# A change to a kernel

A Trainium2 kernel in Tile for eight cores. Each change is traced through the code before it is run; then its result is given, and at the end why.

## The inputs

From the reference program:

~~~python
kernel_name = 'mk_seq_preln_d1_jaxref_r8_ea5418'
~~~

The reference program's inputs, by name, type and shape, before any split over the cores:

~~~text
L0_attn_x: bfloat16 [2, 1024, 256]
L0_attn_W_K: bfloat16 [16, 128, 256]
L0_attn_W_Q: bfloat16 [16, 128, 256]
L0_attn_W_V: bfloat16 [16, 128, 256]
L0_attn_W_O: bfloat16 [256, 2048]
L0_ffn_router_weight: bfloat16 [32, 256]
L0_ffn_e_score_correction_bias: bfloat16 [32]
L0_ffn_gate_proj: bfloat16 [32, 128, 256]
L0_ffn_up_proj: bfloat16 [32, 128, 256]
L0_ffn_down_proj: bfloat16 [32, 256, 128]
L0_ffn_shared_gate: bfloat16 [256, 256]
L0_ffn_shared_up: bfloat16 [256, 256]
L0_ffn_shared_down: bfloat16 [256, 256]
~~~

## The kernel

This version passes the check below. Lines that stand in the diff are not repeated here, as marked.

~~~python
# ... lines 1 to 15 stand in the diff
    nc = tc.nc
    x = ins["L0_attn_x"].rearrange("b t d -> (b t) d")
    out = outs[0].rearrange("b t d -> (b t) d")
    wq = ins["L0_attn_W_Q"].rearrange("h i d -> (h i) d")
    wk = ins["L0_attn_W_K"].rearrange("h i d -> (h i) d")
    wv = ins["L0_attn_W_V"].rearrange("h i d -> (h i) d")
    wo = ins["L0_attn_W_O"]
    rw = ins["L0_ffn_router_weight"]
    rb = ins["L0_ffn_e_score_correction_bias"]
    wg = ins["L0_ffn_gate_proj"].rearrange("e i d -> (e i) d")
# ... lines 26 to 45 stand in the diff
            return t
# ... lines 47 to 337 stand in the diff
~~~

## The check

Each version is built for the chip and then run in the instruction-level simulator with its race detector on. The run must end, and the outputs must be finite and agree with the reference within bounds. A version can fail by a data race, a semaphore race, a deadlock, NaN or inf, wrong values, a read of memory that it has not written, or a refusal by the build. The simulator fills memory that was never written with NaN and refuses most reads of bytes that still belong to an earlier tile. Tile gives a tile its slot at its first write; tiles of one tag take their slots in the order in which the code first writes them, while other ready work may be reordered; a deadlock over slots is found when the kernel is built. The race detector takes semaphore waits and drains, with what follows from them, as order. Queue order serves between TensorE's matmuls and transposes, except in the row-tile case below; on another engine it does not order a compute instruction's write after an earlier compute instruction's read, whatever the distance. It also counts as data races, when nothing orders them, two engines on one PSUM bank and 32-partition quadrant, reads included; two matmuls from different row tiles of one tiling mode into one bank and quadrant; and two Pool instructions in which different Q7 cores both read or both write the same 16 partitions, the cores being counted from each operand's start partition. A wait on an engine's compute instruction covers its earlier compute instructions. Most reads of SBUF or PSUM bytes last written under another tensor's name are refused, padding included.

## Change 1, to the kernel above

~~~diff
--- before.py
+++ after.py
@@ -1,15 +1,17 @@
 import concourse.bass as bass
 from concourse import mybir
 from concourse.masks import make_identity
+from contextlib import ExitStack
 BF = mybir.dt.bfloat16
 F32 = mybir.dt.float32
 FH = mybir.dt.float16
-SHIFT = -3.0
 ALU = mybir.AluOpType
 ACTF = mybir.ActivationFunctionType
 AX = mybir.AxisListType
+ENG = mybir.EngineType
 RG = [list(range(8))]
 SCALE = 128 ** -0.5
+SHIFT = -3.0
 def input_shard_spec():
     return {}
 def kernel(tc, ins, outs):
@@ -26,20 +28,22 @@
     wu = ins["L0_ffn_up_proj"].rearrange("e i d -> (e i) d")
     wd = ins["L0_ffn_down_proj"].rearrange("e h i -> (e h) i")
     sg, su, sd = ins["L0_ffn_shared_gate"], ins["L0_ffn_shared_up"], ins["L0_ffn_shared_down"]
+    V, A, G, PE = nc.vector, nc.scalar, nc.gpsimd, nc.tensor
     pid = nc.sync.partition_id()
-    gpid = nc.gpsimd.partition_id()
-    from contextlib import ExitStack
     with ExitStack() as ctx:
         cp = ctx.enter_context(tc.sbuf_pool(name="cp", bufs=1))
-        wk2 = ctx.enter_context(tc.sbuf_pool(name="wk2", bufs=2))
+        w2 = ctx.enter_context(tc.sbuf_pool(name="w2", bufs=2))
+        hp = ctx.enter_context(tc.sbuf_pool(name="hp", bufs=4))
         dr = ctx.enter_context(tc.tile_pool(name="dr", bufs=1, space=bass.MemoryType.DRAM))
-        pm = ctx.enter_context(tc.psum_pool(name="pm", bufs=2))
+        pS = ctx.enter_context(tc.psum_pool(name="pS", bufs=3))
+        pZ = ctx.enter_context(tc.psum_pool(name="pZ", bufs=3))
+        pM = ctx.enter_context(tc.psum_pool(name="pM", bufs=2))
+        ctx.enter_context(tc.manual_schedule(engines={ENG.PE, ENG.Activation, ENG.DVE, ENG.Pool, ENG.SP}))
         xs = []
         for c in range(4):
             t = cp.tile([128, 4, 256], BF, name=f"x{c}")
-            nc.scalar.dma_start(out=t[:], in_=x[c * 512:(c + 1) * 512, :].rearrange("(j p) d -> p j d", p=128))
+            A.dma_start(out=t[:], in_=x[c * 512:(c + 1) * 512, :].rearrange("(j p) d -> p j d", p=128))
             xs.append(t)
-        wT = {}
         def loadT(name, src, rows, cols):
             t = cp.tile([128, cols // 128, rows], BF, name=name)
             nc.sync.dma_start_transpose(out=t[:], in_=src)
@@ -47,291 +51,393 @@
         wqT = loadT("wqT", wq[bass.ds(pid * 256, 256), :], 256, 256)
         wkT = loadT("wkT", wk[bass.ds(pid * 256, 256), :], 256, 256)
         wvT = loadT("wvT", wv[bass.ds(pid * 256, 256), :], 256, 256)
+        woT = loadT("woT", wo[:, bass.ds(pid * 256, 256)], 256, 256)
         mine = cp.tile([128, 3072], BF, name="mine")
         nc.sync.dma_start_transpose(out=mine[:, 0:1024].rearrange("p (a r) -> p a r", a=2), in_=wg[bass.ds(pid * 512, 512), :])
         nc.sync.dma_start_transpose(out=mine[:, 1024:2048].rearrange("p (a r) -> p a r", a=2), in_=wu[bass.ds(pid * 512, 512), :])
         nc.sync.dma_start_transpose(out=mine[:, 2048:3072].rearrange("p (a r) -> p a r", a=1), in_=wd[bass.ds(pid * 1024, 1024), :])
-        woT = loadT("woT", wo[:, bass.ds(pid * 256, 256)], 256, 256)
-        rwT = loadT("rwT", rw[:, :], 32, 256)
-        sgT = loadT("sgT", sg[:, :], 256, 256)
-        suT = loadT("suT", su[:, :], 256, 256)
-        sdT = loadT("sdT", sd[:, :], 256, 256)
         xo = cp.tile([128, 2, 256], BF, name="xo")
         xv = x.rearrange("(T cc rp) d -> cc rp T d", T=2, cc=2)
         for cc in range(2):
-            nc.gpsimd.dma_start(out=xo[cc * 64:(cc + 1) * 64, :, :], in_=xv[cc][bass.ds(gpid * 64, 64), :, :])
+            nc.sync.dma_start(out=xo[cc * 64:(cc + 1) * 64, :, :], in_=xv[cc][bass.ds(pid * 64, 64), :, :])
         bias = cp.tile([128, 32], BF, name="bias")
-        nc.gpsimd.dma_start(out=bias[:], in_=rb.rearrange("(o e) -> o e", o=1).broadcast_to([128, 32]))
+        nc.sync.dma_start(out=bias[:], in_=rb.rearrange("(o e) -> o e", o=1).broadcast_to([128, 32]))
+        shn = []
+        for nm, src in (("sgn", sg), ("sun", su), ("sdn", sd)):
+            t = cp.tile([128, 2, 256], BF, name=nm)
+            A.dma_start(out=t[:], in_=src.rearrange("(a p) d -> p a d", p=128))
+            shn.append(t)
+        rwn = cp.tile([32, 256], BF, name="rwn")
+        A.dma_start(out=rwn[:], in_=rw[:, :])
+        identh = cp.tile([128, 128], FH, name="identh")
+        make_identity(nc, identh[:])
+        mhalf = cp.tile([128, 4], F32, name="mhalf")
+        G.memset(mhalf[:], -0.5)
+        shift = cp.tile([128, 1], F32, name="shift")
+        G.memset(shift[:], SHIFT)
         ident = cp.tile([128, 128], BF, name="ident")
         make_identity(nc, ident[:])
-        identh = cp.tile([128, 128], FH, name="identh")
-        make_identity(nc, identh[:])
-        identf = cp.tile([128, 128], F32, name="identf")
-        make_identity(nc, identf[:])
-        shift = cp.tile([128, 1], F32, name="shift")
-        nc.gpsimd.memset(shift[:], SHIFT)
-        mhalf = cp.tile([128, 4], F32, name="mhalf")
-        nc.gpsimd.memset(mhalf[:], -0.5)
         vx = []
         for c in range(4):
             t = cp.tile([128, 4, 2, 129], FH, name=f"vx{c}")
-            nc.gpsimd.memset(t[:, :, :, 128:129], 1.0)
+            G.memset(t[:, :, :, 128:129], 1.0)
             vx.append(t)
-        gall = cp.tile([128, 8, 3072], BF, name="gall")
-        with tc.collective(replica_groups=RG, shared_outs=[gall[:]], sems=1, stream="w") as cc_:
-            (recv,) = cc_.sems
-            inc = cc_.remote_dma_broadcast_einops(gall[:], mine[:], remote_sem=recv, repeat="R p f -> S p R f")
-            cc_.wait_inc(recv, inc, acquire=[gall[:]])
-        xT, qT, kT = [], [], []
-        def ln_chunk(c, ps):
-            st = wk2.tile([128, 4, 6], F32, name="st")
-            mv = wk2.tile([128, 4, 2], F32, name="mv")
-            ve = wk2.tile([128, 4], F32, name="ve")
-            rs = wk2.tile([128, 4], F32, name="rs")
-            xn = wk2.tile([128, 4, 256], FH, name="xn")
+        identf = cp.tile([128, 128], F32, name="identf")
+        tri = cp.tile([128, 8, 8], F32, name="tri")
+        rwf = cp.tile([128, 2, 32], F32, name="rwf")
+        biasf = cp.tile([128, 32], F32, name="biasf")
+        rall = cp.tile([128, 32], F32, name="rall")
+        def late_consts():
+            make_identity(nc, identf[:])
+            G.memset(tri[:], 1.0)
+            G.affine_select(out=tri[:], in_=tri[:], compare_op=ALU.is_gt, fill=0.0, base=0,
+                            pattern=[[1, 8], [-1, 8]], channel_multiplier=0)
+            G.tensor_copy(biasf[:], bias[:])
+        xT = [cp.tile([128, 2, 512], FH, name=f"xT{c}") for c in range(4)]
+        qT = [cp.tile([128, 2, 512], FH, name=f"qT{c}") for c in range(4)]
+        kT = [cp.tile([128, 2, 512], FH, name=f"kT{c}") for c in range(4)]
+        lnst = {}
+        def ln_stats(c):
+            st = w2.tile([128, 4, 6], F32, name="st")
+            mv = w2.tile([128, 4, 2], F32, name="mv")
+            ve = w2.tile([128, 4], F32, name="ve")
+            rs = w2.tile([128, 4], F32, name="rs")
             for j in range(4):
-                nc.vector.bn_stats(out=st[:, j, :], in_=xs[c][:, j, :])
+                V.bn_stats(out=st[:, j, :], in_=xs[c][:, j, :])
             for j in range(4):
-                nc.vector.bn_aggr(out=mv[:, j, :], in_=st[:, j, :])
-            nc.vector.tensor_scalar_add(ve[:], mv[:, :, 1], 1e-5)
-            nc.gpsimd.tensor_tensor(out=rs[:], in0=ve[:], in1=mhalf[:], op=ALU.pow)
+                V.bn_aggr(out=mv[:, j, :], in_=st[:, j, :])
+            V.tensor_scalar_add(ve[:], mv[:, :, 1], 1e-5)
+            G.tensor_tensor(out=rs[:], in0=ve[:], in1=mhalf[:], op=ALU.pow)
+            lnst[c] = (mv, rs)
+        def ln_apply(c):
+            mv, rs = lnst[c]
+            xn = w2.tile([128, 4, 256], FH, name="xn")
             for j in range(4):
-                nc.vector.tensor_scalar(out=xn[:, j, :], in0=xs[c][:, j, :], scalar1=mv[:, j, 0:1], scalar2=rs[:, j:j + 1],
-                                        op0=ALU.subtract, op1=ALU.mult)
-            t = cp.tile([128, 2, 512], FH, name=f"xT{c}")
-            p = pm.tile([128, 2, 512], FH, name="m")
+                V.tensor_scalar(out=xn[:, j, :], in0=xs[c][:, j, :], scalar1=mv[:, j, 0:1], scalar2=rs[:, j:j + 1],
+                                op0=ALU.subtract, op1=ALU.mult)
+            p = pM.tile([128, 2, 512], FH, name="m")
             for j in range(4):
                 for kb in range(2):
-                    nc.tensor.transpose(p[:, kb, j * 128:(j + 1) * 128], xn[:, j, kb * 128:(kb + 1) * 128], identh[:])
-            nc.vector.tensor_copy(t[:], p[:])
-            xT.append(t)
-        def qkv_chunk(c, ps):
-            for w, lst, nm, eng in ((wqT, qT, "q", "a"), (wkT, kT, "k", "v")):
-                p = ps.tile([128, 2, 512], F32, name="S")
+                    PE.transpose(p[:, kb, j * 128:(j + 1) * 128], xn[:, j, kb * 128:(kb + 1) * 128], identh[:])
+            V.tensor_copy(xT[c][:], p[:])
+        def qkv_unit(c, u):
+            p = pS.tile([128, 512], F32, name="S")
+            if u < 4:
+                w, dst = ((wqT, qT), (wkT, kT))[u // 2]
+                h = u % 2
+                for kb in range(2):
+                    PE.matmul(p[:], lhsT=w[:, kb, h * 128:(h + 1) * 128], rhs=xT[c][:, kb, :], start=kb == 0, stop=kb == 1)
+                A.copy(dst[c][:, h, :], p[:])
+            else:
+                for jj in range(2):
+                    j = (u - 4) * 2 + jj
+                    for kb in range(2):
+                        PE.matmul(p[:, jj * 256:(jj + 1) * 256], lhsT=xT[c][:, kb, j * 128:(j + 1) * 128], rhs=wvT[:, kb, :],
+                                  start=kb == 0, stop=kb == 1)
+                V.tensor_copy(vx[c][:, (u - 4) * 2:(u - 3) * 2, :, 0:128], p[:].rearrange("p (j h e) -> p j h e", j=2, h=2))
+        shT = []
+        def shared_T(i):
+            p = pM.tile([128, 2, 256], BF, name="m")
+            for a in range(2):
+                for kb in range(2):
+                    PE.transpose(p[:, kb, a * 128:(a + 1) * 128], shn[i][:, a, kb * 128:(kb + 1) * 128], ident[:])
+            t = cp.tile([128, 2, 256], BF, name=f"shT{i}")
+            A.copy(t[:], p[:])
+            shT.append(t)
+        def router_T():
+            p = pM.tile([128, 2, 32], BF, name="m")
+            for kb in range(2):
+                PE.transpose(p[:, kb, :], rwn[:, kb * 128:(kb + 1) * 128], ident[0:32, 0:32])
+            A.copy(rwf[:], p[:])
+        def s_step(c, h, u):
+            s = pS.tile([128, 512], F32, name="S")
+            e = hp.tile([128, 512], FH, name="P")
+            P = []
+            off = 0
+            if u < 0:
+                kbs = [(c - 1, u + 4)]
+            else:
+                kbs = [(c, 0)] if u == 0 else [(c, 1)] if u == 1 else [(c, 2), (c, 3)]
+            for kc, kb in kbs:
+                q0 = kb if kc == c else 0
+                n = 512 - q0 * 128
+                PE.matmul(s[:, off:off + n], lhsT=kT[kc][:, h, kb * 128:(kb + 1) * 128], rhs=qT[c][:, h, q0 * 128:],
+                          start=True, stop=True)
+                P.append((e, off, kc, kb, q0))
+                off += n
+            A.activation(out=e[:, 0:off], in_=s[:, 0:off], func=ACTF.Exp, scale=SCALE, bias=shift[:])
+            if u == 2:
+                dv = e[:, 0:512].rearrange("p (a b) -> p a b", a=2)[:, :, 0:128]
+                G.affine_select(out=dv, in_=dv, compare_op=ALU.is_ge, fill=0.0, base=0,
+                                pattern=[[0, 2], [1, 128]], channel_multiplier=-1)
+            elif u >= 0:
+                dv = e[:, 0:128]
+                G.affine_select(out=dv, in_=dv, compare_op=ALU.is_ge, fill=0.0, base=0,
+                                pattern=[[1, 128]], channel_multiplier=-1)
+            return P
+        zst = {}
+        def av_step(c, h, P):
+            for e, off, kc, kb, q0 in P:
+                for qt in range(q0, 4):
+                    b = qt // 2
+                    first = (c, h, b) not in zst
+                    if first:
+                        zst[(c, h, b)] = pZ.tile([128, 2, 129], F32, name="z")
+                    z = zst[(c, h, b)]
+                    PE.matmul(z[:, qt % 2, :], lhsT=e[:, off + (qt - q0) * 128:off + (qt - q0 + 1) * 128],
+                              rhs=vx[kc][:, kb, h, :], start=first, stop=(kc == c and kb == qt), skip_group_check=True)
+        zsb = {}
+        def z_evac(c, h, b):
+            z = zst.pop((c, h, b))
+            i = (c * 2 + h) * 4 + b * 2
+            r = rall[:, i:i + 2].unsqueeze(2)
+            V.reciprocal(r, z[:, :, 128:129])
+            zs = w2.tile([128, 2, 128], FH, name=f"zs{b}")
+            V.tensor_tensor(out=zs[:], in0=z[:, :, 0:128], in1=r.to_broadcast([128, 2, 128]), op=ALU.mult)
+            zsb[(c, h, b)] = zs
+        zTs = {}
+        def z_tr(c, h):
+            p = pM.tile([128, 512], FH, name="m")
+            for qt in range(4):
+                PE.transpose(p[:, qt * 128:(qt + 1) * 128], zsb[(c, h, qt // 2)][:, qt % 2, :], identh[:])
+            zT = w2.tile([128, 512], FH, name=f"zT{h}")
+            V.tensor_copy(zT[:], p[:])
+            zTs[(c, h)] = zT
+        parts = [cp.tile([128, 4, 256], FH, name=f"part{c}") for c in range(4)]
+        def oproj(c, hf):
+            p = pS.tile([128, 512], F32, name="S")
+            for q in range(2):
+                qt = hf * 2 + q
                 for h in range(2):
-                    for kb in range(2):
-                        nc.tensor.matmul(p[:, h, :], lhsT=w[:, kb, h * 128:(h + 1) * 128], rhs=xT[c][:, kb, :],
-                                         start=kb == 0, stop=kb == 1)
-                t = cp.tile([128, 2, 512], FH, name=f"{nm}T{c}")
-                if eng == "a":
-                    nc.scalar.copy(t[:], p[:])
-                else:
-                    nc.vector.tensor_copy(t[:], p[:])
-                lst.append(t)
-            p = ps.tile([128, 4, 256], F32, name="S")
-            for j in range(4):
-                for kb in range(2):
-                    nc.tensor.matmul(p[:, j, :], lhsT=xT[c][:, kb, j * 128:(j + 1) * 128], rhs=wvT[:, kb, :],
-                                     start=kb == 0, stop=kb == 1)
-            nc.vector.tensor_copy(vx[c][:, :, :, 0:128], p[:].rearrange("p j (h e) -> p j h e", h=2))
-        def attn_chunk(c, ps, pz, pp):
-            zTs = []
-            for h in range(2):
-                P = []
-                if c % 2:
-                    for pr in range(2):
-                        s = ps.tile([128, 2, 512], F32, name="S")
-                        for i in range(2):
-                            kb = pr * 2 + i
-                            nc.tensor.matmul(s[:, i, :], lhsT=kT[c - 1][:, h, kb * 128:(kb + 1) * 128], rhs=qT[c][:, h, :],
-                                             start=True, stop=True)
-                        e = pp.tile([128, 1024], FH, name=f"P{pr}")
-                        nc.scalar.activation(out=e[:], in_=s[:].rearrange("p a b -> p (a b)"), func=ACTF.Exp, scale=SCALE, bias=shift[:])
-                        P += [(e, 0, c - 1, pr * 2, 0), (e, 512, c - 1, pr * 2 + 1, 0)]
-                for pr in range(2):
-                    s = ps.tile([128, 1024], F32, name="S")
-                    off = 0
-                    e = pp.tile([128, 1024], FH, name=f"D{pr}")
-                    for i in range(2):
-                        kb = pr * 2 + i
-                        n = 512 - kb * 128
-                        nc.tensor.matmul(s[:, off:off + n], lhsT=kT[c][:, h, kb * 128:(kb + 1) * 128], rhs=qT[c][:, h, kb * 128:],
-                                         start=True, stop=True)
-                        P.append((e, off, c, kb, kb))
-                        off += n
-                    nc.scalar.activation(out=e[:, 0:off], in_=s[:, 0:off], func=ACTF.Exp, scale=SCALE, bias=shift[:])
-                    step = 512 - pr * 256
-                    dv = e[:, 0:2 * step].rearrange("p (a b) -> p a b", a=2)[:, :, 0:128]
-                    nc.gpsimd.affine_select(out=dv, in_=dv, compare_op=ALU.is_ge, fill=0.0, base=0,
-                                            pattern=[[0, 2], [1, 128]], channel_multiplier=-1)
-                z = pz.tile([128, 2, 512], F32, name="z")
-                seen = set()
-                for n, (e, off, kc, kb, q0) in enumerate(P):
-                    for qt in range(q0, 4):
-                        b = qt // 2
-                        o = (qt % 2) * 129
-                        nc.tensor.matmul(z[:, b, o:o + 129], lhsT=e[:, off + (qt - q0) * 128:off + (qt - q0 + 1) * 128],
-                                         rhs=vx[kc][:, kb, h, :], start=b not in seen, stop=(kc == c and kb == qt),
-                                         skip_group_check=True)
-                        seen.add(b)
-                zv = z[:, :, 0:258].rearrange("p b (q e) -> p b q e", q=2)
-                r = wk2.tile([128, 2, 2, 1], F32, name="r")
-                nc.vector.reciprocal(r[:], zv[:, :, :, 128:129])
-                zs = wk2.tile([128, 4, 128], FH, name="zs")
-                nc.vector.tensor_tensor(out=zs[:].rearrange("p (b q) e -> p b q e", b=2), in0=zv[:, :, :, 0:128],
-                                        in1=r[:].to_broadcast([128, 2, 2, 128]), op=ALU.mult)
-                p = pm.tile([128, 512], FH, name="m")
-                for qt in range(4):
-                    nc.tensor.transpose(p[:, qt * 128:(qt + 1) * 128], zs[:, qt, :], identh[:])
-                zT = wk2.tile([128, 512], FH, name=f"zT{h}")
-                nc.vector.tensor_copy(zT[:], p[:])
-                zTs.append(zT)
-            p = ps.tile([128, 4, 256], F32, name="S")
-            for qt in range(4):
-                for h in range(2):
-                    nc.tensor.matmul(p[:, qt, :], lhsT=zTs[h][:].rearrange("p (a f) -> p f a", f=4)[:, qt, :], rhs=woT[:, h, :],
-                                     start=h == 0, stop=h == 1)
-            part = cp.tile([128, 4, 256], FH, name=f"part{c}")
-            nc.vector.tensor_copy(part[:], p[:])
-            return part
+                    PE.matmul(p[:, q * 256:(q + 1) * 256], lhsT=zTs[(c, h)][:].rearrange("p (a f) -> p f a", f=4)[:, qt, :],
+                              rhs=woT[:, h, :], start=h == 0, stop=h == 1)
+            V.tensor_copy(parts[c][:, hf * 2:hf * 2 + 2, :].rearrange("p a b -> p (a b)"), p[:])
         res = [cp.tile([128, 256], FH, name=f"res{T}") for T in range(2)]
-        def reduce_chunk(c, part):
+        def reduce_chunk(c):
+            part = parts[c]
             dst = res[c // 2][(c % 2) * 64:(c % 2) * 64 + 64, :]
-            with tc.collective(replica_groups=RG, shared_outs=[dst], shared_ins=[part[:]], sems=1) as cc_:
+            with tc.collective(replica_groups=RG, shared_outs=[dst], shared_ins=[part[:]], sems=1, stream=f"r{c}") as cc_:
                 (recv,) = cc_.sems
                 inc = cc_.remote_dma_broadcast_einops(dst, part[:], remote_sem=recv, reduce="R (S t) j d -> S (t j) d",
                                                       op=ALU.add)
                 cc_.wait_inc(recv, inc, acquire=[dst], acquire_for_writing=[part[:]])
-        rwf = cp.tile([128, 2, 32], F32, name="rwf")
-        nc.gpsimd.tensor_copy(rwf[:], rwT[:])
-        biasf = cp.tile([128, 32], F32, name="biasf")
-        nc.gpsimd.tensor_copy(biasf[:], bias[:])
-        def route(T):
+        info = [{}, {}]
+        def route_a(T):
             x1 = cp.tile([128, 256], F32, name=f"x1_{T}")
-            nc.vector.tensor_tensor(out=x1[:], in0=res[T][:], in1=xo[:, T, :], op=ALU.add)
-            st = wk2.tile([128, 6], F32, name="st2")
-            mv = wk2.tile([128, 2], F32, name="mv2")
-            ve = wk2.tile([128, 1], F32, name="ve2")
-            rs = wk2.tile([128, 1], F32, name="rs2")
-            nc.vector.bn_stats(out=st[:], in_=x1[:])
-            nc.vector.bn_aggr(out=mv[:], in_=st[:])
-            nc.vector.tensor_scalar_add(ve[:], mv[:, 1:2], 1e-5)
-            nc.gpsimd.tensor_tensor(out=rs[:], in0=ve[:], in1=mhalf[:, 0:1], op=ALU.pow)
-            xn = wk2.tile([128, 256], F32, name="xn2")
-            nc.vector.tensor_scalar(out=xn[:], in0=x1[:], scalar1=mv[:, 0:1], scalar2=rs[:], op0=ALU.subtract, op1=ALU.mult)
-            p = pm.tile([128, 2, 128], F32, name="m")
+            V.tensor_tensor(out=x1[:], in0=res[T][:], in1=xo[:, T, :], op=ALU.add)
+            st = w2.tile([128, 6], F32, name="st2")
+            mv = w2.tile([128, 2], F32, name="mv2")
+            ve = w2.tile([128, 1], F32, name="ve2")
+            rs = w2.tile([128, 1], F32, name="rs2")
+            V.bn_stats(out=st[:], in_=x1[:])
+            V.bn_aggr(out=mv[:], in_=st[:])
+            V.tensor_scalar_add(ve[:], mv[:, 1:2], 1e-5)
+            G.tensor_tensor(out=rs[:], in0=ve[:], in1=mhalf[:, 0:1], op=ALU.pow)
+            xn = w2.tile([128, 256], F32, name="xn2")
+            V.tensor_scalar(out=xn[:], in0=x1[:], scalar1=mv[:, 0:1], scalar2=rs[:], op0=ALU.subtract, op1=ALU.mult)
+            info[T].update(x1=x1, xn=xn)
+        def route_b(T):
+            xn = info[T]["xn"]
+            p = pM.tile([128, 2, 128], F32, name="m")
             for kb in range(2):
-                nc.tensor.transpose(p[:, kb, :], xn[:, kb * 128:(kb + 1) * 128], identf[:])
-            xnf = wk2.tile([128, 2, 128], F32, name="xnf")
+                PE.transpose(p[:, kb, :], xn[:, kb * 128:(kb + 1) * 128], identf[:])
+            xnf = w2.tile([128, 2, 128], F32, name="xnf")
             xnb = cp.tile([128, 2, 128], BF, name=f"xnb{T}")
-            nc.vector.tensor_copy(xnb[:], p[:])
-            nc.vector.tensor_copy(xnf[:], p[:])
-            lg = pm.tile([128, 32], F32, name="m")
+            V.tensor_copy(xnf[:], p[:])
+            V.tensor_copy(xnb[:], p[:])
+            info[T].update(xnf=xnf, xnb=xnb)
+        def route_c(T):
+            xnf = info[T]["xnf"]
+            lg = pM.tile([128, 32], F32, name="m")
             for kb in range(2):
-                nc.tensor.matmul(lg[:], lhsT=xnf[:, kb, :], rhs=rwf[:, kb, :], start=kb == 0, stop=kb == 1)
-            en = wk2.tile([128, 32], F32, name="en")
-            nc.scalar.activation(out=en[:], in_=lg[:], func=ACTF.Exp, scale=-1.0)
-            V = nc.vector
-            den = wk2.tile([128, 32], F32, name="den")
+                PE.matmul(lg[:], lhsT=xnf[:, kb, :], rhs=rwf[:, kb, :], start=kb == 0, stop=kb == 1)
+            en = w2.tile([128, 32], F32, name="en")
+            A.activation(out=en[:], in_=lg[:], func=ACTF.Exp, scale=-1.0)
+            info[T].update(en=en)
+        def route_d(T):
+            en = info[T]["en"]
+            den = w2.tile([128, 32], F32, name="den")
             V.tensor_scalar_add(den[:], en[:], 1.0)
-            sc = wk2.tile([128, 32], F32, name="sc")
+            sc = w2.tile([128, 32], F32, name="sc")
             V.reciprocal(sc[:], den[:])
-            sb = wk2.tile([128, 32], F32, name="sb")
+            sb = w2.tile([128, 32], F32, name="sb")
             V.tensor_tensor(out=sb[:], in0=sc[:], in1=biasf[:], op=ALU.add)
             s4 = sb[:].rearrange("p (g a b) -> p g a b", g=8, a=2)
-            mx = wk2.tile([128, 8, 2], F32, name="mx")
-            sm = wk2.tile([128, 8, 2], F32, name="sm")
+            mx = w2.tile([128, 8, 2], F32, name="mx")
+            sm = w2.tile([128, 8, 2], F32, name="sm")
             V.tensor_tensor(out=mx[:], in0=s4[:, :, :, 0], in1=s4[:, :, :, 1], op=ALU.max)
             V.tensor_tensor(out=sm[:], in0=s4[:, :, :, 0], in1=s4[:, :, :, 1], op=ALU.add)
-            g1 = wk2.tile([128, 8], F32, name="g1")
-            g2 = wk2.tile([128, 8], F32, name="g2")
-            gs = wk2.tile([128, 8], F32, name="gs")
+            g1 = w2.tile([128, 8], F32, name="g1")
+            g2 = w2.tile([128, 8], F32, name="g2")
+            gs = w2.tile([128, 8], F32, name="gs")
             V.tensor_tensor(out=g1[:], in0=mx[:, :, 0], in1=mx[:, :, 1], op=ALU.add)
             V.tensor_tensor(out=g2[:], in0=sm[:, :, 0], in1=sm[:, :, 1], op=ALU.max)
             V.tensor_tensor(out=gs[:], in0=g1[:], in1=g2[:], op=ALU.max)
-            ga = wk2.tile([128, 8, 8], F32, name="ga")
-            gb = wk2.tile([128, 8, 8], F32, name="gb")
+            ga = w2.tile([128, 8, 8], F32, name="ga")
+            gb = w2.tile([128, 8, 8], F32, name="gb")
             gi = gs[:].unsqueeze(2).to_broadcast([128, 8, 8])
             gj = gs[:].unsqueeze(1).to_broadcast([128, 8, 8])
             V.tensor_tensor(out=ga[:], in0=gj, in1=gi, op=ALU.is_gt)
             V.tensor_tensor(out=gb[:], in0=gj, in1=gi, op=ALU.is_equal)
             V.tensor_tensor(out=gb[:], in0=gb[:], in1=tri[:], op=ALU.mult)
             V.tensor_tensor(out=ga[:], in0=ga[:], in1=gb[:], op=ALU.add)
-            rk = wk2.tile([128, 8], F32, name="rk")
+            rk = w2.tile([128, 8], F32, name="rk")
             V.tensor_reduce(out=rk[:], in_=ga[:], axis=AX.X, op=ALU.add)
-            gm = wk2.tile([128, 8], F32, name="gm")
+            gm = w2.tile([128, 8], F32, name="gm")
             V.tensor_scalar(out=gm[:], in0=rk[:], scalar1=3.5, scalar2=None, op0=ALU.is_lt)
-            ms = wk2.tile([128, 8, 4], F32, name="ms")
+            ms = w2.tile([128, 8, 4], F32, name="ms")
             V.tensor_tensor(out=ms[:], in0=sb[:].rearrange("p (g e) -> p g e", g=8),
                             in1=gm[:].unsqueeze(2).to_broadcast([128, 8, 4]), op=ALU.mult)
             msf = ms[:].rearrange("p g e -> p (g e)")
             V.tensor_scalar_add(msf, msf, 0.0)
-            m8 = wk2.tile([128, 8], F32, name="m8")
+            m8 = w2.tile([128, 8], F32, name="m8")
             V.max(out=m8[:], in_=msf)
-            mr = wk2.tile([128, 32], F32, name="mr")
+            mr = w2.tile([128, 32], F32, name="mr")
             V.match_replace(out=mr[:], in_to_replace=m8[:], in_values=msf, imm_value=-3e38)
-            w = wk2.tile([128, 32], F32, name="w")
+            w = w2.tile([128, 32], F32, name="w")
             V.tensor_scalar(out=w[:], in0=mr[:], scalar1=-2e38, scalar2=None, op0=ALU.is_lt)
             V.tensor_tensor(out=w[:], in0=w[:], in1=sc[:], op=ALU.mult)
-            ws = wk2.tile([128, 1], F32, name="ws")
+            ws = w2.tile([128, 1], F32, name="ws")
             V.tensor_reduce(out=ws[:], in_=w[:], axis=AX.X, op=ALU.add)
             V.tensor_scalar_add(ws[:], ws[:], 1e-20)
             V.reciprocal(ws[:], ws[:])
-            cb = wk2.tile([128, 32], BF, name="cb")
+            cb = w2.tile([128, 32], BF, name="cb")
             V.tensor_scalar(out=cb[:], in0=w[:], scalar1=ws[:], scalar2=2.5, op0=ALU.mult, op1=ALU.mult)
-            pt = pm.tile([32, 128], BF, name="m")
-            nc.tensor.transpose(pt[:], cb[:], ident[:])
-            ct = wk2.tile([32, 128], BF, name="ct")
+            info[T].update(cb=cb)
+        def route_e(T):
+            pt = pM.tile([32, 128], BF, name="m")
+            PE.transpose(pt[:], info[T]["cb"][:], ident[:])
+            ct = w2.tile([32, 128], BF, name="ct")
             V.tensor_copy(ct[:], pt[:])
             cd = dr.tile([1, 4096], BF, name=f"cd{T}")
             nc.sync.dma_start(out=cd[:].rearrange("o (e t) -> (o e) t", e=32), in_=ct[:])
             cB = cp.tile([128, 32, 128], BF, name=f"cB{T}")
             nc.sync.dma_start(out=cB[:].rearrange("p e t -> p (e t)"), in_=cd[:].broadcast_to([128, 4096]))
-            return x1, xnb, cB
-        tri = cp.tile([128, 8, 8], F32, name="tri")
-        nc.gpsimd.memset(tri[:], 1.0)
-        nc.gpsimd.affine_select(out=tri[:], in_=tri[:], compare_op=ALU.is_gt, fill=0.0, base=0,
-                                pattern=[[1, 8], [-1, 8]], channel_multiplier=0)
-        with tc.psum_pool(name="ps", bufs=2) as ps, tc.psum_pool(name="pz", bufs=1) as pz, tc.sbuf_pool(name="pp", bufs=2) as pp:
-            info = [None, None]
-            for b in range(2):
-                for c in (2 * b, 2 * b + 1):
-                    ln_chunk(c, ps)
-                    qkv_chunk(c, ps)
-                for c in (2 * b, 2 * b + 1):
-                    part = attn_chunk(c, ps, pz, pp)
-                    reduce_chunk(c, part)
-                if b == 0:
-                    info[0] = route(0)
-        with tc.psum_pool(name="pf", bufs=2, reuse_waits="tile") as pf, tc.sbuf_pool(name="hp", bufs=3) as hp:
-            for T in range(2):
-                if T == 1:
-                    info[1] = route(1)
-                x1, xnb, cB = info[T]
-                y = pf.tile([128, 256], F32, name="y")
-                steps = [(None, 2)] + [(R, 4) for R in range(8)]
-                for si, (R, ne) in enumerate(steps):
-                    g = pf.tile([128, 512], F32, name="g")
-                    u = pf.tile([128, 512], F32, name="u")
-                    n = ne * 128
-                    for e in range(ne):
-                        for kb in range(2):
-                            lw = sgT[:, kb, e * 128:(e + 1) * 128] if R is None else gall[:, R, kb * 512 + e * 128:kb * 512 + (e + 1) * 128]
-                            nc.tensor.matmul(g[:, e * 128:(e + 1) * 128], lhsT=lw, rhs=xnb[:, kb, :], start=kb == 0, stop=kb == 1)
-                    for e in range(ne):
-                        for kb in range(2):
-                            lw = suT[:, kb, e * 128:(e + 1) * 128] if R is None else gall[:, R, 1024 + kb * 512 + e * 128:1024 + kb * 512 + (e + 1) * 128]
-                            nc.tensor.matmul(u[:, e * 128:(e + 1) * 128], lhsT=lw, rhs=xnb[:, kb, :], start=kb == 0, stop=kb == 1)
-                    s = hp.tile([128, 512], BF, name="s")
-                    nc.scalar.activation(out=s[:, 0:n], in_=g[:, 0:n], func=ACTF.Silu)
-                    hh = hp.tile([128, 512], BF, name="hh")
-                    nc.vector.tensor_tensor(out=hh[:, 0:n], in0=s[:, 0:n], in1=u[:, 0:n], op=ALU.mult)
-                    if R is not None:
-                        hc = hp.tile([128, 512], BF, name="hc")
-                        nc.vector.tensor_tensor(out=hc[:], in0=hh[:], in1=cB[:, R * 4:(R + 1) * 4, :].rearrange("p e t -> p (e t)"), op=ALU.mult)
-                        hh = hc
-                    for e in range(ne):
-                        rhs = sdT[:, e, :] if R is None else gall[:, R, 2048 + e * 256:2048 + (e + 1) * 256]
-                        nc.tensor.matmul(y[:], lhsT=hh[:, e * 128:(e + 1) * 128], rhs=rhs,
-                                         start=si == 0 and e == 0, stop=si == 8 and e == 3)
-                o = wk2.tile([128, 256], BF, name="o")
-                nc.vector.tensor_tensor(out=o[:], in0=y[:], in1=x1[:], op=ALU.add)
-                oall = cp.tile([128, 8, 256], BF, name=f"oall{T}")
-                with tc.collective(replica_groups=RG, shared_outs=[oall[:]], sems=1) as cc_:
-                    (recv,) = cc_.sems
-                    inc = cc_.remote_dma_broadcast_einops(oall[:], o[:], remote_sem=recv, repeat="R p f -> S p R f")
-                    cc_.wait_inc(recv, inc, acquire=[oall[:]])
-                ov = out.rearrange("(T cc R p) d -> T cc p R d", T=2, cc=2, R=8)
-                for cc in range(2):
-                    eng = nc.sync if cc == 0 else nc.scalar
-                    eng.dma_start(out=ov[T, cc], in_=oall[cc * 64:(cc + 1) * 64, :, :])
+            info[T].update(cB=cB)
+        ylive = {}
+        def gu_step(T, R):
+            ne = 2 if R is None else 4
+            n = ne * 128
+            xnb = info[T]["xnb"]
+            g = pS.tile([128, 512], F32, name="S")
+            u = pZ.tile([128, 512], F32, name="z")
+            for dst, si, base in ((g, 0, 0), (u, 1, 1024)):
+                for e in range(ne):
+                    for kb in range(2):
+                        lw = shT[si][:, kb, e * 128:(e + 1) * 128] if R is None else \
+                            gall[:, R, base + kb * 512 + e * 128:base + kb * 512 + (e + 1) * 128]
+                        PE.matmul(dst[:, e * 128:(e + 1) * 128], lhsT=lw, rhs=xnb[:, kb, :], start=kb == 0, stop=kb == 1)
+            s = hp.tile([128, 512], BF, name="s")
+            A.activation(out=s[:, 0:n], in_=g[:, 0:n], func=ACTF.Silu)
+            hh = hp.tile([128, 512], BF, name="hh")
+            V.tensor_tensor(out=hh[:, 0:n], in0=s[:, 0:n], in1=u[:, 0:n], op=ALU.mult)
+            if R is not None:
+                hc = hp.tile([128, 512], BF, name="hc")
+                V.tensor_tensor(out=hc[:], in0=hh[:], in1=info[T]["cB"][:, R * 4:(R + 1) * 4, :].rearrange("p e t -> p (e t)"), op=ALU.mult)
+                hh = hc
+            return hh
+        def down_step(T, R, hh, first, last):
+            ne = 2 if R is None else 4
+            if first:
+                ylive[T] = pZ.tile([128, 256], F32, name="z")
+            y = ylive[T]
+            for e in range(ne):
+                rhs = shT[2][:, e, :] if R is None else gall[:, R, 2048 + e * 256:2048 + (e + 1) * 256]
+                PE.matmul(y[:], lhsT=hh[:, e * 128:(e + 1) * 128], rhs=rhs, start=first and e == 0, stop=last and e == ne - 1)
+        def finish(T):
+            o = w2.tile([128, 256], BF, name="o")
+            V.tensor_tensor(out=o[:], in0=ylive[T][:], in1=info[T]["x1"][:], op=ALU.add)
+            oall = cp.tile([128, 8, 256], BF, name=f"oall{T}")
+            with tc.collective(replica_groups=RG, shared_outs=[oall[:]], sems=1, stream=f"o{T}") as cc_:
+                (recv,) = cc_.sems
+                inc = cc_.remote_dma_broadcast_einops(oall[:], o[:], remote_sem=recv, repeat="R p f -> S p R f")
+                cc_.wait_inc(recv, inc, acquire=[oall[:]])
+            ov = out.rearrange("(T cc R p) d -> T cc p R d", T=2, cc=2, R=8)
+            for cc in range(2):
+                eng = nc.sync if cc == 0 else A
+                eng.dma_start(out=ov[T, cc], in_=oall[cc * 64:(cc + 1) * 64, :, :])
+        ln_stats(0)
+        ln_apply(0)
+        ln_stats(1)
+        ln_apply(1)
+        for u in (0, 2, 1, 3, 4, 5):
+            qkv_unit(0, u)
+        for i in range(3):
+            shared_T(i)
+        router_T()
+        gall = cp.tile([128, 8, 3072], BF, name="gall")
+        with tc.collective(replica_groups=RG, shared_outs=[gall[:]], sems=1, stream="w") as cc_:
+            (recv,) = cc_.sems
+            inc = cc_.remote_dma_broadcast_einops(gall[:], mine[:], remote_sem=recv, repeat="R p f -> S p R f")
+            cc_.wait_inc(recv, inc, acquire=[gall[:]])
+        late_consts()
+        steps = []
+        for c in range(4):
+            for h in range(2):
+                for u in ([-4, -3, -2, -1] if c % 2 else []) + [0, 1, 2]:
+                    steps.append((c, h, u))
+        first_of = {c: min(i for i, s in enumerate(steps) if s[0] == c) for c in range(4)}
+        due = {}
+        def at(i, fn):
+            due.setdefault(i, []).append(fn)
+        order = (0, 2, 1, 3, 4, 5)
+        for n, u in enumerate(order):
+            at(n, lambda u=u: qkv_unit(1, u))
+        at(first_of[1] + 0, lambda: ln_stats(2))
+        at(first_of[1] + 2, lambda: ln_apply(2))
+        for n, u in enumerate(order):
+            at(first_of[1] + 4 + n, lambda u=u: qkv_unit(2, u))
+        at(first_of[1] + 8, lambda: ln_stats(3))
+        at(first_of[1] + 11, lambda: ln_apply(3))
+        for n, u in enumerate(order):
+            at(first_of[2] + n, lambda u=u: qkv_unit(3, u))
+        f3 = first_of[3]
+        at(f3 + 2, lambda: route_a(0))
+        at(f3 + 4, lambda: route_b(0))
+        at(f3 + 5, lambda: route_c(0))
+        at(f3 + 6, lambda: route_d(0))
+        at(f3 + 8, lambda: route_e(0))
+        for c in range(4):
+            for h in range(2):
+                last = max(i for i, s in enumerate(steps) if s[:2] == (c, h))
+                at(last + 1, lambda c=c, h=h: z_evac(c, h, 0))
+                at(last + 2, lambda c=c, h=h: z_evac(c, h, 1))
+                fin = c == 3 and h == 1
+                at(last + (3 if fin else 4), lambda c=c, h=h: z_tr(c, h))
+                if h == 1:
+                    at(last + (4 if fin else 5), lambda c=c: oproj(c, 0))
+                    at(last + (4 if fin else 6), lambda c=c: oproj(c, 1))
+                    at(last + (5 if fin else 8), lambda c=c: reduce_chunk(c))
+        n = len(steps)
+        ffn = []
+        for T in range(2):
+            for R in [None] + list(range(8)):
+                ffn.append((T, R))
+        LOOK = 2
+        Ps, hhs = {}, {}
+        total = n + 2
+        i = 0
+        nf = len(ffn)
+        f0 = n - 0
+        at(f0 + 6, lambda: route_a(1))
+        at(f0 + 7, lambda: route_b(1))
+        at(f0 + 7, lambda: route_c(1))
+        at(f0 + 8, lambda: route_d(1))
+        at(f0 + 8, lambda: route_e(1))
+        for i in range(max(n + 2, f0 + nf + LOOK)):
+            if i < n:
+                Ps[i] = s_step(*steps[i])
+            j = i - f0
+            if 0 <= j < nf:
+                hhs[j] = gu_step(*ffn[j])
+            if 0 <= i - 2 < n:
+                c, h, u = steps[i - 2]
+                av_step(c, h, Ps.pop(i - 2))
+            if 0 <= j - LOOK < nf:
+                T, R = ffn[j - LOOK]
+                down_step(T, R, hhs.pop(j - LOOK), R is None, R == 7)
+                if R == 7:
+                    finish(T)
+            for fn in due.pop(i, []):
+                fn()
+        assert not due, due
~~~

### Trace

1. The hunks, in order.
   - Header: `ExitStack` import moved, `ENG` added, `SHIFT` moved.
   - Pools: `w2` (2), `hp` (4), `dr`; PSUM `pS` 3, `pZ` 3, `pM` 2; `tc.manual_schedule` over PE, Activation, DVE, Pool and SP.
   - Loads: `woT` ahead of `mine`; `xo` and `bias` on `nc.sync` with `pid`; shared and router weights loaded plain (`shn`, `rwn`), transposed later on TensorE.
   - Constants: `identf`, `tri`, `biasf` written in `late_consts`; `rall` [128,32] holds reciprocals.
   - Compute cut into units (`ln_stats`, `qkv_unit`, `s_step`, `av_step`, `z_evac`, `z_tr`, `oproj`, `route_a`..`route_e`, `gu_step`, `down_step`, `finish`), some of them placed by a `due` table.
   - Collectives get streams `w`, `r0`..`r3`, `o0`, `o1`.

2. PSUM space. The largest tiles: `S` [128,512] F32 = 2048 bytes, `z` as `u` 2048 bytes, `m` [128,2,512] FH = 2048 bytes. 3+3+2 = 8 banks, exactly the 16 KiB that exist per partition. SBUF: `gall` 48 KiB, `xT/qT/kT` 24, `cB` 16, `parts`, `oall`, `xs` and `vx` about 8 each, `mine` 6, the rest of `cp` roughly 15, `hp` 4 tags × 4 × 1 KiB = 16, `w2` below 30. The sum is well below 208 KiB.

3. Schedule numbers. Even chunks give 3 steps per head, odd ones 7: `first_of` = 0, 6, 20, 26; n = 40; last steps of h=0/h=1 are 2/5, 12/19, 22/25, 32/39. The loop runs to 60, and the latest `due` entry is 48, so `assert not due` holds.

4. Are q, k, v ready? Chunk 1 units run at 0..5, and its first `s_step` is at 6. `ln_stats(2)` at 6, `ln_apply(2)` at 8, units at 10..15, use at 20. `ln_stats(3)` at 14, `ln_apply(3)` at 17, units at 20..25, use at 26. Every reader follows its writer in the code.

5. Is `z` evacuated before its sums are complete? `z_evac(c,h,0)` is due at last+1, one iteration before `av_step(last)`. The last step is u=2 with kb 2 and 3, so `range(q0, 4)` gives qt 2 and 3, both b=1. Bank b=0 ends with u=1, processed at last+1 before the due list. For b=1 the evacuation at last+2 follows `av_step(last)`. The values are complete.

6. Written bits in `z`. `start=first` is true once per bank, for qt 0 or qt 2. That clears the whole bank; qt 1 or 3 then writes 129 other columns with bits clear and overwrites, as the Trainium skill's PSUM page allows for disjoint columns when only the first matmul starts. Later ones accumulate. Each b has its own bank, so VectorE reading b=0 while TensorE adds to b=1 touches different banks.

7. The `z` slots. In attention two are live; the next head first writes at last+3, after both evacuations. At i=40, `(3,1,0)`, `(3,1,1)` and the first `u` make three, which fits. `z_evac` frees b=0 at 40 and b=1 at 41; `u` is freed by the `hh` multiply of its own step. At i=42 `down_step(0, None)` writes `y`, which lives to `finish(0)` at i=50. Could `y` block a fourth later tile? Under strict rotation it would; but a slot is given at first write from the free ones, and with `y` held two slots remain while each `u` is released at once. The next `y` is written at i=51, after `finish(0)`. No cycle follows.

8. Other slots. `P`: step i, i-1, i-2 live, 3 of 4. `hh`/`hc`: LOOK 2, so 3 of 4. `S` and `m` are evacuated by the unit that writes them. `zs0` of two heads may be live at last+4; two slots serve. `zT` of chunk 1 is last read at 25, and chunk 2 writes at 26. `mv`, `rs`: stats(2) comes after apply(0).

9. `s_step` reads. For u=2, n = 256 and 128, off = 384; the mask view of `e[:, 0:512]` touches 0:128 and 256:384, all inside the written 384 columns. `av_step` reads at most to 384. For u=0 and u=1 the mask covers 0:128. The old pattern and condition are kept, so no unwritten bytes are read.

10. Shared weights. `shn[i][q, a, kb*128+p]` goes to column a*128+q of plane kb, so `shT[p,kb,r]` equals the old DMA-transposed layout; `sdT[:, e, :]` likewise. `router_T` with a 32×32 identity yields `rwf[p,kb,e]`. BF output to PSUM is legal for a transpose, with unit steps and even runs. `identf`, `tri` and `biasf` are written by `late_consts()` before the loop, and `route_b(0)` is at 34-4 = 30.

11. Routing and collectives. `reduce_chunk` falls at 13, 27, 33, 44; `route_a(0)` at 28 and `route_a(1)` at 46 follow their pairs. `route_e(0)` is at 34 before `gu_step` at 40; `xnb` for T=1 is made at 47 and used at 49, `cB` made at 48 and used at 50. For c=3: evacuations at 40 and 41, `z_tr` 42, both `oproj` 43. All in order. Could a receive wait deadlock in fixed order? Each wait needs only work that every core issues earlier, in the same code order, so there is no cross-core cycle. How the collective places its waits is not printed.

12. Operand legality. `hh`, `zs` and `o` each take one PSUM input; GpSimd touches only SBUF (`e`, `ve`, `tri`). `rall[:, i:i+2]` with i at most 30 stays inside 32 columns. `r` is written by `reciprocal` and read by the next VectorE op, with the tile dependency tracked.
 
13. Accumulating `oproj`, `qkv_unit` and `gu_step`: each group in a shared bank ends before the next `start`, so a clear harms no open sum. `y` has its bank to itself across 34 matmuls, started once at R None.

14. Transposes and remote writes: all DMA transposes are on `nc.sync`, one stream. On the own core those filling `mine` precede its broadcast, and the shared-weight ones are gone; this hunk lowers the exposure.

15. Weighing. No fault was followed to an end. The riskiest access is the long-lived `y` in `pZ` beside the rotating `u`; it is closed by the release of `u` in `V.tensor_tensor(out=hh...)` and by `finish(0)` at 50 preceding the next `y`. Next is the early `z_evac` of b=0, closed by `range(q0, 4)`. What remains is a deadlock through unseen slot or collective rules. The forecast is a pass.

Verdict before the run: it passes the check (chance of passing: 77 in 100).

### Result

The version passed the check.

## Why change 1 passed

A near version read memory that it had not written, or went out of bounds:

~~~text
concourse.bass_interp.WorkerFailure: Worker process crashed during simulation: 2 (exit code 1), 3 (exit code 1), 4 (exit code 1), 6 (exit code 1)
Worker 2 raised RuntimeError: Attempt to read data for sbuf tensor res1_195 (id: 51) accessed memory that's partially uninitialized
(The other workers' errors are in this exception's `raised`, and on stderr.)
~~~

From that version to this one:

~~~diff
--- before.py
+++ after.py
@@ -403,9 +403,10 @@
                 at(last + 1, lambda c=c, h=h: z_evac(c, h, 0))
                 at(last + 2, lambda c=c, h=h: z_evac(c, h, 1))
-                at(last + 4, lambda c=c, h=h: z_tr(c, h))
+                fin = c == 3 and h == 1
+                at(last + (3 if fin else 4), lambda c=c, h=h: z_tr(c, h))
                 if h == 1:
-                    at(last + 5, lambda c=c: oproj(c, 0))
-                    at(last + 6, lambda c=c: oproj(c, 1))
-                    at(last + 8, lambda c=c: reduce_chunk(c))
+                    at(last + (4 if fin else 5), lambda c=c: oproj(c, 0))
+                    at(last + (4 if fin else 6), lambda c=c: oproj(c, 1))
+                    at(last + (5 if fin else 8), lambda c=c: reduce_chunk(c))
         n = len(steps)
         ffn = []
@@ -419,8 +420,8 @@
         nf = len(ffn)
         f0 = n - 0
-        at(f0 + 4, lambda: route_a(1))
-        at(f0 + 5, lambda: route_b(1))
-        at(f0 + 6, lambda: route_c(1))
-        at(f0 + 6, lambda: route_d(1))
+        at(f0 + 6, lambda: route_a(1))
+        at(f0 + 7, lambda: route_b(1))
+        at(f0 + 7, lambda: route_c(1))
+        at(f0 + 8, lambda: route_d(1))
         at(f0 + 8, lambda: route_e(1))
         for i in range(max(n + 2, f0 + nf + LOOK)):
~~~

The place that could most easily break is `route_a(1)`, which reads all of `res[1]` in `in0=res[T][:]`. `reduce_chunk(2)` fills partitions 0 to 63 of that tile and `reduce_chunk(3)` fills 64 to 127, by `(c % 2) * 64`.

The deciding rule is a settled fact about collectives: `cc_.wait_inc(recv, inc, acquire=[dst], ...)` holds this core's later reads and writes of `dst`, and its later writes of `part`. A read that the code emits before the collective gets no wait. The `due` table is therefore what puts the read after the write.

With n = 40, the last step of chunk 3 is 39. Here `reduce_chunk(3)` runs at 39+5 = 44 and `route_a(1)` at `f0 + 6` = 46. The partial sums are ready too: `z_evac` at 40 and 41, `z_tr` at 42, both `oproj` calls at 43.

In the near version the reduce stood at `last + 8` = 47 and `route_a(1)` at `f0 + 4` = 44, three trips too early. Only the collective that fills the half from chunk 2, at 33, had been emitted. The message agrees: `res1_195` is "partially uninitialized". It names no partitions; by `(c % 2) * 64` the half that nothing had yet filled is 64 to 127.

On a chip. No chip run of this version is shown, and a pass in the simulator leaves that open.

The trace in hindsight. The forecast was right. Step 11 decided it: the reduces at 13, 27, 33 and 44, with `route_a(1)` at 46, give the order the near version lacked. Step 15 instead called the long-lived `y` riskiest; the near run failed at `res1_195`.

Step 3 is false in "The loop runs to 60": `range(60)` ends at 59, where `finish(1)` runs. Its other counts hold. Step 9 is false in "The old pattern and condition are kept" for u=0 and u=1, whose pattern is now `[[1, 128]]` alone; the condition is kept, and the columns masked are written ones.

Step 7 rested on an assumption about which slot a new `z` tile takes, and step 11 on unprinted wait placement. The pass settles the slot doubt for the build. The wait doubt falls to a settled fact: `wait_inc` holds no engine by default, while later accesses of the acquired buffers do wait.

To carry over. When work is placed by a table of step numbers, compute for each consumer of a collective's destination the trip of every collective that fills part of that tile, and check that the read is emitted after the last of them.
